# A change to a kernel

A Trainium2 kernel in raw Bass. Each change is traced through the code before it is run; then its result is given, and at the end why.

## The inputs

From the reference program:

~~~python
kernel_name = 'mk_lm_tower_d1_tok_ids256_r4_a0cb89'
~~~

The reference program's inputs, by name, type and shape:

~~~text
x: int32 [8, 512]
L0_tok_emb: float32 [64, 128]
L0_tok_W_upd: float32 [128, 128]
L0_tok_b_upd: float32 [128]
L0_tok_W_f: float32 [128, 128]
L0_tok_b_f: float32 [128]
L0_tok_decay_param: float32 [1]
L0_tok_norm_g: float32 [128]
L0_tok_norm_b: float32 [128]
L0_tok_cms_ln_g: float32 [4, 128]
L0_tok_cms_ln_b: float32 [4, 128]
L0_tok_cms_W1: float32 [4, 128, 512]
L0_tok_cms_b1: float32 [4, 512]
L0_tok_cms_W2: float32 [4, 512, 128]
L0_tok_cms_b2: float32 [4, 128]
L0_tok_head_W: float32 [128, 64]
L0_tok_head_b: float32 [64]
L0_attn_t: float32 [4]
L0_attn_w_qkv: float32 [64, 384]
L0_attn_mem_kv: float32 [2, 4, 32, 4]
L0_attn_w_out: float32 [128, 64]
L0_attn_b_out: float32 [64]
L0_attn_g_out: float32 [64]
L0_attn_g_pre: float32 [64]
L0_ffn_gamma: float32 [64]
L0_ffn_beta: float32 [64]
L0_ffn_Wr: float32 [64, 8]
L0_ffn_br: float32 [8]
L0_ffn_W1: float32 [8, 64, 128]
L0_ffn_b1: float32 [8, 128]
L0_ffn_W2: float32 [8, 128, 64]
L0_ffn_b2: float32 [8, 64]
~~~

## The kernel

This version passes the check below. Parts that the changes do not touch are left out, as marked.

~~~python
import concourse.bass as bass
from concourse import mybir
from contextlib import ExitStack
fp32 = mybir.dt.float32
fp32r = mybir.dt.float32r
i32 = mybir.dt.int32
u32 = mybir.dt.uint32
ALU = mybir.AluOpType
ACT = mybir.ActivationFunctionType
AX = mybir.AxisListType
P = 128
B, S, V = 8, 512, 64
NT = S // P
D, L = 128, 4
F = 4 * D // P
D2 = 64
HEADS, DH, NMEM = 4, 32, 4
E = 8
EPS = 1e-5
FREE = 1
SKEW = 4
REPEATS = 3
AHEAD = 5
SPREAD_BY_PE = 3
HALF = B // 2
HEAD_BANK = (7, 6)
HIDDEN_BANK = (0, 4)
EARLY_HEADS = 5
FIRST_LAP = -B - 1
W1_BANK = (0, 5, 4, 5)
POOL_ROWS = (3, 4, 5)
W2_ORDER = (3, 0, 1, 2)
TOKC = B
C_BUPD, C_BF, C_NG, C_NB = 0, 1, 2, 3
C_LNG, C_LNB, C_B2 = 4, 8, 12
C_B1 = 16
C_GPRE, C_GAMMA, C_BETA = 32, 33, 34
C_EB1 = 35
C_MK = 43
NCOL = 47
R_HEADB, R_BOUT, R_GOUT, R_BR, R_DECAY = 0, 64, 128, 192, 200
NROW = 201
# ... lines 43 to 49 stand in the diff
def place_ffn(j):
    return 2 * j + 5 if j < 3 else B + j
def q_bank(b):
    return 6 if b < 7 else 1
def product_bank(b):
    return 7 if b < 7 else 5
def ez_bank(b):
    return 6 if b < 5 else 1
def logits_bank(p):
    return 1 if p else 6
def gates_bank(b):
    return 1 if b else 2
GROUPS = ((0, 4), (4, 2), (6, 2))
GROUP_OF = (0, 0, 0, 0, 1, 1, 2, 2)
def spread_bank(n):
# ... lines 65 to 72 stand in the diff
    def inc(self, instruction):
        instruction.then_inc(self.semaphore, 1)
        self.n += 1
        return self.n
    def wait(self, value):
        self.engine.wait_ge(self.semaphore, value)
def build(nc, tok_in, emb_in, wupd_in, wf_in, w1_in, w2_in, headw_in, cols_in, rows_in, cons_in,
          wqkv_in, wout_in, memv_in, wr_in, ew1_in, ew2_in, eb2_in, out_hbm):
    ctx = ExitStack()
    with ctx:
        def sb(name, shape, dt=fp32):
            return ctx.enter_context(nc.sbuf_tensor(name, shape, dt))
        def sem(name):
            return ctx.enter_context(nc.semaphore(name))
        x = sb("x", [P, B, S])
        w_all = sb("w_all", [P, L, 2, F, 2, P])
        hid = sb("hid", [P, 2, F, S])
        hid_hi = sb("hid_hi", [P, 2, F, S], fp32r)
        hid_lo = sb("hid_lo", [P, 2, F, S], fp32r)
        xn = sb("xn", [P, 2, S])
        xn_hi = sb("xn_hi", [P, 2, S], fp32r)
        xn_lo = sb("xn_lo", [P, 2, S], fp32r)
        hh = sb("hh", [P, 2, B, NT * D2])
        cols = sb("cols", [P, NCOL])
        rows = sb("rows", [P, NROW])
# ... lines 98 to 107 left out
        scratch = sb("scratch", [P, 8, S])
        rstd_row = sb("rstd_row", [P, 4, S])
# ... lines 110 to 116 left out
        stack2 = cons[:, K_II:K_II + D2]
# ... lines 118 to 125 left out
        h1 = hh[:, 1, :, :]
# ... lines 127 to 154 left out
        qT = sb("qT", [P, 2, S])
# ... lines 156 to 163 left out
        KEXP = S + NMEM
# ... lines 165 to 182 left out
        kstat = sb("kstat", [P, 2, 6])
        R = B * NT
        zst1 = two_rows(ew1_raw[:, :], 0, S)
        lg, eq1, oh1, eq2, oh2, wgt = (scratch[:, n // 2, n % 2 * R * E:(n % 2 + 1) * R * E]
                                       .rearrange("p (r e) -> p r e", e=E) for n in range(6))
        w_pad = w_all[:, 0:2, :, :, :, :].rearrange("p l w f h n -> p (l w f h) n")
        top = sb("top", [P, 8, R])
        def group(p):
            first, count = GROUPS[p]
            return slice(first * NT, (first + count) * NT)
        def group_size(p):
            return GROUPS[p][1] * NT
        z_all = hid_hi[:, :, :, :].rearrange("p a f s -> p (a f s)")
        wT_all = hid_lo[:, :, :, :].rearrange("p a f s -> p (a f s)")
        NHG, NSLOT = 4, 6
        hw_hi = weights_space[:, 5120:5120 + NSLOT * S].bitcast(fp32r)
        hg = hid[:, 0, :, :]
        y_sb = scratch[:, 5:7, :]
        def hw(s):
            return hid[:, 1, s, :] if s < 4 else x[:, s - 4, :]
        def hw_lo(s):
            if s < 4:
                return (xn_hi, xn_lo)[s // 2][:, s % 2, :]
            return weights_space[:, 4096 + (s - 4) * S:4096 + (s - 3) * S].bitcast(fp32r)
# ... lines 207 to 212 stand in the diff
        ld_tok = [sem(f"ld_tok{c}") for c in range(TOKC)]
        own_dve, own_pool = sem("own_dve"), sem("own_pool")
        mhalf_set = sem("mhalf_set")
        embt_done, embt_copied = sem("embt_done"), sem("embt_copied")
        u_done, u_ready = sem("u_done"), sem("u_ready")
        tmem_done = sem("tmem_done")
        tanh_done = sem("tanh_done")
        tables_ready = sem("tables_ready")
        w1_scaled, w1_centred = sem("w1_scaled"), sem("w1_centred")
        w1_hi_ready, w1_lo_ready = sem("w1_hi_ready"), sem("w1_lo_ready")
        w2_hi_ready, w2_lo_ready = sem("w2_hi_ready"), sem("w2_lo_ready")
        folds_done, folds_ready = sem("folds_done"), sem("folds_ready")
        late_scaled, late_hi_ready = sem("late_scaled"), sem("late_hi_ready")
        wout_gained = sem("wout_gained")
        wqkv_ready, late_weights = sem("wqkv_ready"), sem("late_weights")
        onehot_dve, onehot_pool = sem("onehot_dve"), sem("onehot_pool")
        decay_done, looked_up = sem("decay_done"), sem("looked_up")
        decay_copied, scanned, pre_ready = sem("decay_copied"), sem("scanned"), sem("pre_ready")
        x_t, stats_ready, rstd_ready = sem("x_transposed"), sem("stats_ready"), sem("rstd_ready")
        rstd_stored, rstd_loaded = sem("rstd_stored"), sem("rstd_loaded")
        rstd_bc, normed, x_ready = sem("rstd_broadcast"), sem("normed"), sem("x_ready")
        x0_ready, memory_looked_up = sem("x0_ready"), sem("memory_looked_up")
        xhi_ready, xlo_ready = sem("xhi_ready"), sem("xlo_ready")
        mm1_done, gelu_done = sem("mm1_done"), sem("gelu_done")
# ... lines 237 to 259 left out
        hwlo_dve, hwlo_pool = sem("hwlo_dve"), sem("hwlo_pool")
        e2_done, y_done, y_copied = sem("e2_done"), sem("y_done"), sem("y_copied")
        yt_done, out_ready = sem("yt_done"), sem("out_ready")
        stored = [sem("stored0"), sem("stored1")]
        def per_tile(ap, width):
            return ap.unsqueeze(2).broadcast_to([P, NT, width])
        def tiles(ap, width=D2):
            return ap.rearrange("p (t c) -> p t c", c=width)
# ... lines 268 to 274 left out
        def _(sp):
            def load(name, dst, src):
                sp.dma_start(dst, src).then_inc(ld[name], 16)
            def load_tokens(c):
                piece = slice(c * (B * S // TOKC), (c + 1) * (B * S // TOKC))
                sp.dma_start(toks[:, piece], tok_in[piece].partition_broadcast(P)).then_inc(ld_tok[c], 16)
# ... lines 281 to 284 left out
            load("rows", rows[:, :], rows_in.partition_broadcast(P))
            load("wf", wf, wf_in)
            for c in range(3):
                load_tokens(c)
            load("w1", w1_raw.rearrange("p l n -> p (l n)"), w1_in)
            for c in range(3, 5):
                load_tokens(c)
            load("w2", w2_raw[:, :, :].rearrange("p l n -> p (l n)"), w2_in)
            for c in range(5, TOKC):
                load_tokens(c)
            load("headw", headw[:, :], headw_in)
            load("wqkv", wqkv_raw[:, :], wqkv_in)
            load("wout", wout[:, 0:D2], wout_in)
            load("memv", memv[:, :], memv_in)
            load("wr", wr_raw[:, :], wr_in)
            load("ew1", ew1_raw[:, :], ew1_in)
            load("ew2", ew2_raw[:, :, :].rearrange("p e n -> p (e n)"), ew2_in)
            load("eb2", eb2_raw[:, :], eb2_in)
            for j in range(SPREAD_BY_PE, L * B):
                slot = j % 4
                if j < SPREAD_BY_PE + L:
                    sp.wait_ge(w2_lo_ready, j - SPREAD_BY_PE + 1)
                sp.wait_ge(rstd_ready, B + j + 1)
                sp.dma_start(roots_hbm[slot].rearrange("(p t) -> p t", t=NT), rstd[:, slot, :]).then_inc(rstd_stored, 16)
                sp.wait_ge(rstd_stored, (j - SPREAD_BY_PE + 1) * 16)
# ... lines 310 to 319 stand in the diff
            own = Own(pool, own_pool)
            pool.memset(two[:, :], 2.0)
            pool.memset(eps_row[:, :], EPS)
            pool.memset(mhalf[:, :], -0.5).then_inc(mhalf_set, 1)
            def w2_lo(i):
                l = W2_ORDER[i]
                pool.wait_ge(w2_hi_ready, i + 1)
                pool.tensor_tensor(w_all[:, l, 1, :, 1, :].bitcast(fp32r),
                                   w2_raw[:, l, :].rearrange("p (f n) -> p f n", f=F),
                                   w_all[:, l, 1, :, 0, :], ALU.subtract).then_inc(w2_lo_ready, 1)
            def inverse_root_of_pair(n):
                pool.wait_ge(stats_ready, n + 2 + FREE)
                st, vi = stats6[:, n % 4:n % 4 + 2, :, :], var_in[:, n % 4:n % 4 + 2, :, :]
                own.inc(pool.tensor_tensor(vi[:, :, 0, :], st[:, :, :, 1], st[:, :, :, 4], ALU.subtract))
                v = own.inc(pool.tensor_tensor(vi[:, :, 1, :], st[:, :, :, 2], st[:, :, :, 5], ALU.add))
                own.wait(v)
                v = own.inc(pool.tensor_scalar(vi[:, :, 1, :], vi[:, :, 1, :], 4.0 / D, 4.0 * EPS, ALU.mult, ALU.add))
                own.inc(pool.tensor_tensor(vi[:, :, 0, :], vi[:, :, 0, :], vi[:, :, 0, :], ALU.mult))
                own.wait(v + 1)
                v = own.inc(pool.tensor_tensor(vi[:, :, 2, :], vi[:, :, 0, :], vi[:, :, 1, :], ALU.add))
                own.wait(v)
                half = mhalf[:, :].rearrange("p (k t) -> p k t", t=NT)
                v = own.inc(pool.tensor_tensor(vi[:, :, 0, :], vi[:, :, 2, :], half, ALU.pow))
                own.wait(v)
                twos = two[:, :].unsqueeze(1).broadcast_to([P, 2, NT])
                pool.tensor_tensor(rstd[:, n % 4:n % 4 + 2, :], vi[:, :, 0, :], twos, ALU.mult).then_inc(rstd_ready, 2)
            def inverse_root_of_row(n, slot):
                pool.wait_ge(stats_ready, n + 1 + FREE)
                st, vi = stats6[:, slot, :, :], var_in[:, slot, :, :]
                own.inc(pool.tensor_tensor(vi[:, 0, :], st[:, :, 1], st[:, :, 4], ALU.subtract))
                v = own.inc(pool.tensor_tensor(vi[:, 1, :], st[:, :, 2], st[:, :, 5], ALU.add))
                own.wait(v)
                v = own.inc(pool.tensor_scalar(vi[:, 1, :], vi[:, 1, :], 4.0 / D, 4.0 * EPS, ALU.mult, ALU.add))
                own.inc(pool.tensor_tensor(vi[:, 0, :], vi[:, 0, :], vi[:, 0, :], ALU.mult))
                own.wait(v + 1)
                v = own.inc(pool.tensor_tensor(vi[:, 2, :], vi[:, 0, :], vi[:, 1, :], ALU.add))
# ... lines 356 to 359 left out
            def one_hot(n):
                pool.wait_ge(ld_tok[n], 16)
                pool.tensor_scalar(onehot[:, n * S:(n + 1) * S], toks[:, n * S:(n + 1) * S], vocab_id, None,
# ... lines 363 to 383 left out
            def roots_of(b):
                pool.wait_ge(mv0_ready, b + 1)
                own.inc(pool.tensor_scalar(sr_in[:, b, 0, :], mv0[:, b, :, 1], EPS / 64e24, None, ALU.max))
                v = own.inc(pool.tensor_tensor(sr_in[:, b, 1, :], mv0[:, b, :, 1], eps_row[:, 0:NT], ALU.add))
                own.wait(v)
                half = mhalf[:, :].rearrange("p (k t) -> p k t", t=NT)
                pool.tensor_tensor(sr[:, b, :, :], sr_in[:, b, :, :], half, ALU.pow).then_inc(sr_ready, 1)
            def centred(b):
                if b >= 2:
                    pool.wait_ge(res_ready, b - 1)
                pool.tensor_tensor(tiles(xc[:, b % 2, :]), tiles(h0[:, b, :]), per_tile(mv0[:, b, :, 0], D2),
                                   ALU.subtract).then_inc(xc_ready, 1)
            def residual_base(b):
# ... lines 397 to 399 left out
                v = own.inc(pool.tensor_tensor(tiles(xc[:, b % 2, :]), tiles(xc[:, b % 2, :]),
                                               per_tile(sr[:, b, 1, :], D2), ALU.mult))
                own.wait(v)
                pool.tensor_tensor(h0[:, b, :], h0[:, b, :], xc[:, b % 2, :], ALU.add).then_inc(res_ready, 1)
# ... lines 404 to 408 left out
            def expert_norm(b, k):
# ... lines 410 to 412 left out
                v = own.inc(pool.tensor_tensor(vi[:, 1, :], st[:, :, 2], st[:, :, 5], ALU.add))
                own.wait(v)
                v = own.inc(pool.tensor_scalar(vi[:, 1, :], vi[:, 1, :], 4.0 / D2, 4.0 * EPS * EPS / (1.0 + EPS),
                                               ALU.mult, ALU.add))
                own.inc(pool.tensor_tensor(vi[:, 0, :], vi[:, 0, :], vi[:, 0, :], ALU.mult))
                own.inc(pool.tensor_tensor(vi[:, 2, :], st[:, :, 1], st[:, :, 4], ALU.add))
                own.wait(v + 1)
                v = own.inc(pool.tensor_tensor(vi[:, 1, :], vi[:, 1, :], vi[:, 0, :], ALU.add))
# ... lines 421 to 426 left out
                pool.tensor_tensor(s1_shift[:, k, :], vi[:, 2, :], s1[:, k, :], ALU.mult).then_inc(s1_ready, 1)
            for b in range(3):
                roots_of(b)
                centred(b)
                if b:
                    residual_base(b - 1)
            for m in range(FIRST_LAP, 0):
                a, e, f = m + 9, m + 6, m + 5
                if f >= 0:
                    expert_norm(f, f % 2)
                if a + 3 < B:
                    centred(a + 3)
                if e >= 0:
                    output_norm(e, e % 2)
                if a + 3 < B:
                    roots_of(a + 3)
                if a + 2 < B:
                    residual_base(a + 2)
            def hidden_lo(n):
                slot = n % NSLOT
                pool.wait_ge(hwhi_act, n + 1)
                pool.tensor_tensor(hw_lo(slot), hw(slot), hw_hi[:, slot * S:(slot + 1) * S].bitcast(fp32),
                                   ALU.subtract).then_inc(hwlo_pool, 1)
            for n in range(UNITS):
# ... lines 451 to 457 stand in the diff
        @block.scalar
        def _(act):
            act.preload_act_table(ACT.Gelu)
            act.wait_ge(ld["rows"], 16)
            act.activation(small[:, 0:1], rows[:, R_DECAY:R_DECAY + 1], ACT.Tanh, scale=0.5).then_inc(tanh_done, 1)
            def decays(n):
                act.wait_ge(decay_done, n + 1)
                if n >= 2:
                    act.wait_ge(scanned, n - 1 + FREE)
                act.activation(scratch[:, 2 + n % 2, :], bank[n % 2], ACT.Copy).then_inc(decay_copied, 1)
            def affine(n):
                act.wait_ge(normed, place_in(n) + 1 + FREE)
                act.activation(x[:, n, :], x[:, n, :], ACT.Identity, bias=cols[:, C_NB:C_NB + 1],
                               scale=cols[:, C_NG:C_NG + 1]).then_inc(x0_ready, 1)
            def w1_in(l):
                act.activation(scratch[:, 4 + l, :], w1_raw[:, l, :], ACT.Copy,
                               scale=cols[:, C_LNG + l:C_LNG + l + 1]).then_inc(w1_scaled, 1)
            def w2_hi(i):
                l = W2_ORDER[i]
                act.activation(w_all[:, l, 1, :, 0, :].bitcast(fp32r),
                               w2_raw[:, l, :].rearrange("p (f n) -> p f n", f=F), ACT.Copy).then_inc(w2_hi_ready, 1)
            def w1_hi(l):
                act.wait_ge(w1_centred, l + 1)
                act.activation(w_all[:, l, 0, :, 0, :].bitcast(fp32r),
                               bank[W1_BANK[l]].rearrange("p (f n) -> p f n", f=F),
                               ACT.Copy).then_inc(w1_hi_ready, 1)
# ... lines 484 to 508 left out
            def xhi(j):
                act.wait_ge(normed, place_ffn(j) + 1 + FREE)
                act.activation(xn_hi[:, j % 2, :], xn[:, j % 2, :], ACT.Copy).then_inc(xhi_ready, 1)
# ... lines 512 to 515 left out
            def hidden_hi_of(j, p):
                act.wait_ge(gelu_done, j * F + 2 * p + 2)
                act.activation(hid_hi[:, j % 2, 2 * p:2 * p + 2, :], hid[:, j % 2, 2 * p:2 * p + 2, :],
                               ACT.Copy).then_inc(hhi_ready, 1)
            def projection_scale():
                for n in ("wqkv", "wr"):
                    act.wait_ge(ld[n], 16)
                for dst, src, gain in ((wqkv_g[:, :], wqkv_raw[:, :], C_GPRE), (wr_g[:, :], wr_raw[:, :], C_GAMMA)):
                    act.activation(dst, src, ACT.Copy, scale=cols[:, gain:gain + 1]).then_inc(late_scaled, 1)
            def projections_hi():
                act.wait_ge(late_scaled, 2)
                act.activation(wqkv[:, 0, :], wqkv_g[:, :], ACT.Copy).then_inc(late_hi_ready, 1)
                act.activation(wr[:, 0, :], wr_g[:, :], ACT.Copy).then_inc(late_hi_ready, 1)
            def halves(ap, h):
                return ap[:, h * (E * P // 2):(h + 1) * (E * P // 2)]
            def expert_scale(h):
                if h == 0:
                    act.wait_ge(ld["ew1"], 16)
                act.activation(halves(ew1_g, h), halves(ew1_raw, h), ACT.Copy,
                               scale=cols[:, C_GAMMA:C_GAMMA + 1]).then_inc(late_scaled, 1)
            def first_layer_hi(h):
                act.wait_ge(late_scaled, 3 + h)
                act.activation(halves(ew1[:, 0, :], h), halves(ew1_g, h), ACT.Copy).then_inc(late_hi_ready, 1)
            def second_layer_hi():
                act.wait_ge(ld["ew2"], 16)
                act.activation(ew2[:, :, 0, :], ew2_raw[:, :, :], ACT.Copy).then_inc(late_hi_ready, 1)
            def expert_bias_hi():
                act.wait_ge(ld["eb2"], 16)
                act.activation(eb2_hi[:, :], eb2_raw[:, :], ACT.Copy).then_inc(late_hi_ready, 1)
            def z_hi(b, k):
                act.wait_ge(z_ready, b + 1)
                act.activation(tiles(zst[:, k, :], 2 * D2)[:, :, 0:D2].bitcast(fp32r), tiles(zf[:, k, :]),
                               ACT.Copy).then_inc(zhi_ready, 1)
# ... lines 549 to 579 left out
            def z_turned(b, k):
                act.wait_ge(z_t, b + 1)
                act.activation(zt[:, k, :], bank[4 * k], ACT.Copy).then_inc(zt_ready, 1)
            def exp_k(b, k):
                act.wait_ge(kmax_ready, b + 1)
                act.activation(kexp[:, k, 0:S], bank[4 * k + 1], ACT.Exp, bias=kstat[:, k, 1:2],
                               accum_out=kstat[:, k, 2:3])
                act.activation(kexp[:, k, S:S + NMEM], cols[:, C_MK:C_MK + NMEM], ACT.Exp,
# ... lines 588 to 591 left out
            def copy_v(b, k):
                act.wait_ge(qsub_ready, b + 1)
                act.activation(tiles(v_sb[:, k, :], P), qv_view[:, :, 1, :], ACT.Copy).then_inc(v_ready, 1)
            def k_turned(b, k):
                act.wait_ge(k_t, b + 1)
                act.activation(kT[:, k, :], bank[4 - 4 * k], ACT.Copy)
                act.activation(memT[0:NMEM, k, :], bank[4 * k + 1][0:NMEM, 0:P], ACT.Copy).then_inc(kt_ready, 1)
            def q_turned(b, k):
                act.wait_ge(q_t, b + 1)
                act.activation(qT[:, k, :], bank[q_bank(b)], ACT.Copy).then_inc(qt_ready, 1)
            def output_squares(b, k):
                act.wait_ge(o_done, b + 1)
                act.activation(tiles(osq[:, k, :]), o_view(b)[:, 0, :, :], ACT.Square).then_inc(osq_ready, 1)
            def ez_of(b, k):
# ... lines 606 to 608 left out
                for t in range(NT):
                    tile = slice(t * D2, (t + 1) * D2)
                    last = act.activation(ezf[:, k, tile], h1[:, b, :][:, tile], ACT.Identity,
                                          bias=s1_shift[:, k, t:t + 1], scale=s1[:, k, t:t + 1])
                last.then_inc(ez_ready, 1)
            def ez_hi(b, k):
                act.wait_ge(ez_ready, b + 1)
                act.activation(tiles(zst1[:, k, :], 2 * D2)[:, :, 0:D2].bitcast(fp32r),
                               tiles(ezf[:, k, :]), ACT.Copy).then_inc(ezhi_ready, 1)
            def expert_z_turned(b):
                act.wait_ge(ez_t, b + 1)
                act.activation(z_all[:, b * S:(b + 1) * S], bank[ez_bank(b)], ACT.Copy).then_inc(eza_ready, 1)
# ... lines 621 to 624 left out
            def copy_gates(b):
                act.wait_ge(gates_t, b + 1)
                act.activation(wT_all[:, b * S:(b + 1) * S], bank[gates_bank(b)], ACT.Copy,
# ... lines 628 to 632 left out
            for m in range(FIRST_LAP, 0):
                a, c, d, e, f = m + 9, m + 8, m + 7, m + 6, m + 5
                if e >= 0:
                    output_squares(e, e % 2)
                if c >= 0:
                    k_turned(c, c % 2)
                if a < B:
                    exp_k(a, a % 2)
                if m == -1:
                    act.preload_act_table(ACT.Gelu)
                if f >= 0:
                    ez_of(f, f % 2)
                    ez_hi(f, f % 2)
                if d >= 0:
                    q_turned(d, d % 2)
                if a < B:
                    exp_q(a, a % 2)
                if a + 2 < B:
                    z_hi(a + 2, a % 2)
                if m == -1:
                    gate(0)
                if 0 < a and a + 1 < B:
                    z_turned(a + 1, (a + 1) % 2)
                if f >= 0:
                    expert_z_turned(f)
                if m == -1:
                    copy_gates(0)
                if a < B:
# ... lines 661 to 667 stand in the diff
                               bias=eb1_fold[:, n % E:n % E + 1]).then_inc(eg_done, 1)
            def hidden_hi(n):
                slot = n % NSLOT
                act.wait_ge(hw_ready, n + 1)
                act.activation(hw_hi[:, slot * S:(slot + 1) * S], hw(slot), ACT.Copy).then_inc(hwhi_act, 1)
            for n in range(UNITS + SKEW + 2):
                m, u = divmod(n, E)
                if u == 4 and m + 5 < B:
                    ez_of(m + 5, (m + 5) % 2)
                if u == SKEW + 1 and n >= E:
                    copy_sum(m - 1)
                if n < UNITS:
                    gelu(n)
                if 1 <= n <= UNITS:
                    hidden_hi(n - 1)
                if u == 0 and 0 < m <= 3:
                    expert_z_turned(m + 4)
                if u == 5 and m + 5 < B:
                    ez_hi(m + 5, (m + 5) % 2)
                if n == 1:
                    q_turned(7, 1)
                if u == 0 and m + 6 < B:
                    output_squares(m + 6, m % 2)
                if u == 3 and m in (2, 4):
# ... lines 692 to 695 left out
        def _(dve):
            own = Own(dve, own_dve)
            for free in (stats_ready, normed, scanned, out_ready):
                dve.sem_inc(free, FREE)
# ... lines 700 to 703 left out
            v = own.inc(dve.tensor_scalar(uT, bank[7][:, 0:P], cols[:, C_BUPD:C_BUPD + 1], None, ALU.add))
# ... lines 705 to 709 left out
            own.inc(dve.tensor_scalar(small[:, 1:2], small[:, 0:1], 0.5, 0.5, ALU.mult, ALU.add))
            own.inc(dve.tensor_scalar(small[:, 2:3], small[:, 0:1], -0.5, 0.5, ALU.mult, ALU.add))
            v = own.inc(dve.tensor_scalar(small[:, 3:4], vocab_id, 0.0, None, ALU.is_equal))
            own.wait(v)
            v = own.inc(dve.scalar_tensor_tensor(small[:, 4:5], small[:, 2:3], small[:, 3:4], small[:, 1:2],
                                                 ALU.mult, ALU.add))
# ... lines 716 to 725 left out
            own.inc(dve.tensor_scalar(tab_full[:, 2, :], emb2, small[:, 7:8], None, ALU.add))
            v = own.inc(dve.tensor_scalar(tab_full[:, 1, :], bank[5][:, 0:P], small[:, 8:9], None, ALU.add))
# ... lines 728 to 732 left out
            def row_stats(slot, waited):
                dve.wait_ge(x_t, waited)
                for t in range(NT):
                    last = dve.bn_stats(stats6[:, slot, t, :], bank[TB][:, t * P:(t + 1) * P])
                last.then_inc(stats_ready, 1)
            def one_hot(n):
                dve.wait_ge(ld_tok[n], 16)
                dve.tensor_scalar(onehot[:, n * S:(n + 1) * S], toks[:, n * S:(n + 1) * S], vocab_id, None,
                                  ALU.is_equal).then_inc(onehot_dve, 1)
            def scan(n):
                dve.wait_ge(decay_copied, n + 1)
                dve.wait_ge(memory_looked_up, n + 1)
                dve.tensor_tensor_scan(x[:, n, :], scratch[:, 2 + n % 2, :], bank[2 + n % 2], 0.0,
                                       ALU.mult, ALU.add).then_inc(scanned, 1)
            def pre(n):
                dve.wait_ge(scanned, n + 1 + FREE)
                dve.wait_ge(looked_up, n + 1)
                dve.scalar_tensor_tensor(x[:, n, :], x[:, n, :], small[:, 9:10],
                                         bank[4], ALU.add, ALU.add).then_inc(pre_ready, 1)
# ... lines 752 to 762 left out
            for n in range(B):
# ... lines 764 to 773 left out
                if n == 7:
                    dve.wait_ge(folds_done, 1)
                    dve.tensor_tensor(eb1_fold[:, :], bank[5][:, L * F:L * F + E], cols[:, C_EB1:C_EB1 + E], ALU.add)
                    dve.tensor_tensor(br_fold[:, :], bank[5][:, L * F + E:L * F + 2 * E], rows[:, R_BR:R_BR + E], ALU.add)
                    dve.tensor_tensor(b1_fold[:, :], bank[5][:, 0:L * F], cols[:, C_B1:C_B1 + L * F],
                                      ALU.add).then_inc(folds_ready, 1)
# ... lines 780 to 800 left out
            def residual(j):
                dve.wait_ge(mm2_done, j + 1)
                dve.scalar_tensor_tensor(x[:, j % B, :], bank[YB + j % 2], cols[:, C_B2 + j // B:C_B2 + j // B + 1],
                                         x[:, j % B, :], ALU.add, ALU.add).then_inc(x_ready, 1)
# ... lines 805 to 820 left out
            def first_layer_lo(h):
                part = slice(h * (E * P // 2), (h + 1) * (E * P // 2))
                dve.wait_ge(late_hi_ready, 3 + h)
                dve.tensor_tensor(ew1[:, 1, part], ew1_g[:, part], ew1[:, 0, part].bitcast(fp32),
# ... lines 825 to 838 left out
            def expert_bias(v):
                own.wait(v)
                dve.tensor_tensor(eb2[0:4 * E, 0:D2], eb2_mix[:, :], eb2_hi[:, :].bitcast(fp32),
                                  ALU.add).then_inc(late_weights, 1)
            def row_moments(src, st, out):
# ... lines 844 to 846 left out
                for t in range(NT):
                    last = dve.bn_aggr(out[:, t, :], st[:, t, :])
                return last
            def head_moments(b):
                dve.wait_ge(h0_ready, b + 1)
                row_moments(tiles(h0[:, b, :]), st0[:, b, :, :], mv0[:, b, :, :]).then_inc(mv0_ready, 1)
            def z_of(b, k):
# ... lines 854 to 857 left out
                dve.tensor_tensor(tiles(zf[:, k, :]), tiles(xc[:, k, :]), per_tile(sr[:, b, 0, :], D2),
                                  ALU.mult).then_inc(z_ready, 1)
            def z_lo(b, k):
                dve.wait_ge(zhi_ready, b + 1)
                st = tiles(zst[:, k, :], 2 * D2)
                dve.tensor_tensor(st[:, :, D2:2 * D2].bitcast(fp32r), tiles(zf[:, k, :]), st[:, :, 0:D2],
                                  ALU.subtract).then_inc(zlo_ready, 1)
            def head_out(b):
                dve.wait_ge(head_done, b + 1)
                dve.tensor_tensor(tiles(h0[:, b, :]), tiles(bank[HEAD_BANK[b % 2]][:, 0:NT * D2]), row64(R_HEADB),
                                  ALU.add).then_inc(h0_ready, 1)
# ... lines 869 to 942 left out
            def softmaxes(b, k):
                dve.wait_ge(qexp_ready, b + 1)
                v = own.inc(dve.reduce_sum(qsum[:, k, :], q_by_head(b), AX.X))
                v_k = own.inc(dve.tensor_scalar(kstat[:, k, 4:5], kstat[:, k, 2:3], kstat[:, k, 3:4], float(DH) ** 0.5,
                                                ALU.add, ALU.mult))
# ... lines 948 to 958 left out
            def scaled_m(b, k, v):
                own.wait(v)
                dve.wait_ge(m_done, b + 1)
                dve.scalar_tensor_tensor(mx_sb[:, b % 4, :], bank[4 * k + 1][:, 2 * P:3 * P], kstat[:, k, 5:6],
                                         bout_share[:, :], ALU.mult, ALU.add).then_inc(m_ready, 1)
            def output_sums(b, k):
                dve.wait_ge(osq_ready, b + 1)
                dve.reduce_sum(osum[:, k, :], tiles(osq[:, k, :]), AX.X).then_inc(osum_ready, 1)
            def scaled_output(b, k):
                dve.wait_ge(r2_ready, b + 1)
                dve.wait_ge(res_ready, b + 1)
                for t in range(NT):
                    tile = slice(t * D2, (t + 1) * D2)
                    last = dve.scalar_tensor_tensor(h1[:, b, :][:, tile], o_view(b)[:, 1, t, :], r2[:, k, t:t + 1],
                                                    h0[:, b, :][:, tile], ALU.mult, ALU.add)
                last.then_inc(h1_ready, 1)
            def residual_moments(b, k):
                dve.wait_ge(h1_ready, b + 1)
                for t in range(NT):
                    last = dve.bn_stats(st1[:, k, t, :], tiles(h1[:, b, :])[:, t, :])
                last.then_inc(st1_ready, 1)
            def expert_z_lo(b, k):
                dve.wait_ge(ezhi_ready, b + 1)
                st = tiles(zst1[:, k, :], 2 * D2)
                dve.tensor_tensor(st[:, :, D2:2 * D2].bitcast(fp32r), tiles(ezf[:, k, :]), st[:, :, 0:D2],
# ... lines 984 to 990 left out
            def take_logits(p):
# ... lines 992 to 994 left out
                chain(dve.tensor_tensor(l, parts[:, :, 0, :], br_fold[:, :].unsqueeze(1).broadcast_to([P, group_size(p), E]),
                                        ALU.add))
                dve.tensor_tensor(l, parts[:, :, 1, :], l, ALU.add).then_inc(logits_taken, 1)
# ... lines 998 to 1012 left out
            def second_max(p, v):
# ... lines 1014 to 1016 left out
                chain(dve.scalar_tensor_tensor(l, o1, -3e38, l, ALU.mult, ALU.add))
# ... lines 1018 to 1029 left out
            def weights(p, v):
# ... lines 1031 to 1033 left out
                own.inc(dve.tensor_tensor(total, o1, o2, ALU.add))
# ... lines 1035 to 1037 left out
                own.inc(dve.tensor_tensor(w, w, total, ALU.add))
# ... lines 1039 to 1078 left out
                    scaled_output(e, e % 2)
                if a + 2 < B:
                    z_lo(a + 2, a % 2)
                if e >= 0:
                    residual_moments(e, e % 2)
                if m == -2:
                    take_logits(0)
                if m == -1:
                    v = weights(0, v)
                    gates_out(0, v)
                if m == -2:
                    v = first_max(0)
                if a == 1:
                    head_out(7)
                if a < 3:
                    head_moments(a + 5)
            def dve_job(n):
                slot = n % NSLOT
                dve.wait_ge(eg_done, n + 1)
                dve.wait_ge(wb_done, n + 1)
                dve.tensor_tensor(hw(slot), hg[:, n % NHG, :], bank[spread_bank(n)],
                                  ALU.mult).then_inc(hw_ready, 1)
            def hidden_lo(n):
                slot = n % NSLOT
                dve.wait_ge(hwhi_act, n + 1)
# ... lines 1104 to 1111 stand in the diff
                    output_sums(m + 6, m % 2)
                if u == 7 and m + 6 < B:
                    residual_moments(m + 6, m % 2)
                if n < UNITS:
                    dve_job(n)
                if m in (1, 3):
                    p = (m + 1) // 2
                    if u == 2:
                        take_logits(p)
                    if u == 3:
                        v = first_max(p)
                if u == 0 and n >= 2 * E:
                    output(m - 2)
                if m in (2, 4):
                    p = m // 2
                    if u == 0:
                        v = first_hot(p, v)
                    if u == 2:
                        v = second_max(p, v)
                    if u == 3:
                        v = second_hot(p, v)
                    if u == 5:
                        v = weights(p, v)
                    if u == 6:
                        gates_out(p, v)
                if u == 6 and m + 6 < B:
# ... lines 1138 to 1144 stand in the diff
            def mm(out, lhsT, rhs, start=True, stop=True):
                return pe.matmul(out, lhsT, rhs, start=start, stop=stop)
            pe.wait_ge(ld["cons"], 16)
            pe.wait_ge(ld["emb"], 16)
            pe.transpose(bank[6][:, 0:P], emb2, ident).then_inc(embt_done, 1)
            pe.wait_ge(ld["wupd"], 16)
            pe.wait_ge(embt_copied, 1)
            mm(bank[7][:, 0:P], wupd, embT).then_inc(u_done, 1)
            pe.wait_ge(ld["wf"], 16)
            pe.wait_ge(ld["cols"], 16)
            pe.wait_ge(u_ready, 2)
            mm(bank[4][:, 0:1], centre, cols[:, C_BF:C_BF + 1])
            mm(bank[5][:, 0:P], uT, wf).then_inc(tmem_done, 1)
            def turn(src, ready, count, n, every_fourth=False):
                pe.wait_ge(ready, count)
                pe.wait_ge(stats_ready, n + FREE)
                fourths = src.rearrange("p (q t) -> p t q", t=NT)
                for t in range(NT):
                    part = fourths[:, t, :] if every_fourth else src[:, t * P:(t + 1) * P]
                    last = pe.transpose(bank[TB][:, t * P:(t + 1) * P], part, ident)
                last.then_inc(x_t, 1)
            def broadcast(slot, n):
                pe.wait_ge(rstd_ready, n + 1)
                pe.wait_ge(normed, n + FREE)
                for t in range(NT):
                    last = pe.transpose(bank[BB][:, t * P:(t + 1) * P], rstd[:, slot, t:t + 1].broadcast_to([P, P]), ident)
                last.then_inc(rstd_bc, 1)
            def look_up(n):
                row = onehot[:, n * S:(n + 1) * S]
# ... lines 1174 to 1179 left out
                mm(bank[n % 2], tab[:, 0, :], row).then_inc(decay_done, 1)
                if n >= 2:
                    pe.wait_ge(scanned, n - 1 + FREE)
                mm(bank[2 + n % 2], tab[:, 1, :], row).then_inc(memory_looked_up, 1)
            def look_up_embedding(n):
                if n >= 1:
                    pe.wait_ge(pre_ready, n)
                mm(bank[4], tab[:, 2, :], onehot[:, n * S:(n + 1) * S]).then_inc(looked_up, 1)
            def keep_clock_at(n, to):
                for _ in range(REPEATS):
                    mm(to[:, 2 * L * F:S], tab[:, 2, :], onehot[:, n * S + 2 * L * F:(n + 1) * S])
            def bias_fold(l):
                for f in range(F):
                    last = mm(bank[5][:, l * F + f:l * F + f + 1], w1_raw[:, l, f * P:(f + 1) * P],
                              cols[:, C_LNB + l:C_LNB + l + 1])
            def centre_w1(l):
# ... lines 1196 to 1204 left out
                mm(bank[W1_BANK[l]], centre, scratch[:, 4 + l, :]).then_inc(w1_centred, 1)
            def expert_fold(experts, router=False):
                beta = cols[0:D2, C_BETA:C_BETA + 1]
                first = L * F
                for e in experts:
                    last = mm(bank[5][:, first + e:first + e + 1], ew1_raw[0:D2, e * P:(e + 1) * P], beta)
                if router:
                    last = mm(bank[5][:, first + E:first + 2 * E], beta.broadcast_to([D2, P]), wr_raw[0:D2, :])
                    last.then_inc(folds_done, 1)
            for _ in range(2):
                mm(bank[3][:, 0:448], ident, cons[:, 0:448])
# ... lines 1216 to 1219 left out
            for n in range(1, B):
# ... lines 1221 to 1228 left out
                if n == 7:
                    pe.wait_ge(scanned, 7 + FREE)
# ... lines 1231 to 1256 left out
            def up(j):
                pe.wait_ge(xlo_ready, j + 1)
                for f in range(F):
# ... lines 1260 to 1263 left out
                    mm(bank[f], hi, xn_hi[:, j % 2, :], stop=False)
                    mm(bank[f], hi, xn_lo[:, j % 2, :], start=False, stop=False)
                    mm(bank[f], lo, xn_hi[:, j % 2, :], start=False).then_inc(mm1_done, 1)
            def down(j):
# ... lines 1268 to 1275 left out
                for f in range(F):
# ... lines 1277 to 1280 left out
                    mm(bank[YB + j % 2], hi, hid_hi[:, j % 2, f, :], start=f == 0, stop=False)
                    mm(bank[YB + j % 2], hi, hid_lo[:, j % 2, f, :], start=False, stop=False)
                    last = mm(bank[YB + j % 2], lo, hid_hi[:, j % 2, f, :], start=False, stop=f == F - 1)
                last.then_inc(mm2_done, 1)
            def head(b):
# ... lines 1286 to 1288 left out
                for t in range(NT):
                    last = mm(bank[HEAD_BANK[b % 2]][:, t * D2:(t + 1) * D2], x[:, b, t * P:(t + 1) * P], headw[:, :])
                last.then_inc(head_done, 1)
            for j in range(L * B):
# ... lines 1293 to 1305 left out
                if j == L * B - EARLY_HEADS:
                    pe.wait_ge(ld["headw"], 16)
                    pe.wait_ge(normed, B + SPREAD_BY_PE + FREE)
                if j == L * B - EARLY_HEADS + 1:
                    pe.wait_ge(stats_ready, B * (L + 1) + FREE)
# ... lines 1311 to 1314 left out
            def turn_z(src, dst):
                for t in range(NT):
                    last = pe.transpose(dst[:, t * P:(t + 1) * P], src[:, t * P:(t + 1) * P], ident)
                return last
# ... lines 1319 to 1331 left out
            def keys(b, k):
# ... lines 1333 to 1336 left out
                mm(kb, wqkv[:, 0, P:2 * P], zt[:, k, :], stop=False)
                mm(kb, wqkv[:, 1, P:2 * P], zt[:, k, :], start=False).then_inc(k_done, 1)
            def queries_and_values(b, k):
# ... lines 1340 to 1342 left out
                for t in range(NT):
                    for h in range(2):
                        w = wqkv[:, h, :].rearrange("p (c n) -> p c n", c=3)[:, 0:3:2, :]
                        last = mm(qv_view[:, t, :, :], zt[:, k, t * P:(t + 1) * P], w, start=h == 0, stop=h == 1)
                last.then_inc(qv_done, 1)
            def k_transposes(b, k):
# ... lines 1349 to 1352 left out
                pe.transpose(bank[4 * k + 1][0:NMEM, 0:P], kexp[:, k, S:S + NMEM], ident).then_inc(k_t, 1)
            def context(b, k):
# ... lines 1355 to 1357 left out
                for t in range(NT):
                    mm(cb, v_sb[:, k, t * P:(t + 1) * P], kT[:, k, t * P:(t + 1) * P], start=t == 0, stop=False)
                mm(cb, memv[:, :], memT[0:NMEM, k, :], start=False).then_inc(ctx_done, 1)
            def q_transposes(b, k):
# ... lines 1362 to 1364 left out
                for t in range(NT):
                    last = pe.transpose(to[:, t * P:(t + 1) * P], q_sb[:, b, t * P:(t + 1) * P], ident)
                last.then_inc(q_t, 1)
                turned["q"] += 1
            def projected_context(b, k):
                pe.wait_ge(ctm_ready, b + 1)
                mm(bank[4 * k + 1][:, 2 * P:3 * P], ctm[:, k, :], wout[:, :]).then_inc(m_done, 1)
            def keep_clock(c):
                spare = bank[4 - 4 * (c % 2)]
                for _ in range(REPEATS):
                    mm(spare, wqkv[:, 0, P:2 * P], zt[:, 1 - c % 2, :])
            def attend(b, k):
# ... lines 1377 to 1380 left out
                for t in range(NT):
                    last = mm(o_view(b)[:, :, t, :], qT[:, k, t * P:(t + 1) * P],
                              mx_sb[:, b % 4, :].rearrange("p (w c) -> p w c", w=2))
                last.then_inc(o_done, 1)
# ... lines 1385 to 1389 left out
            def logits(p):
                wait_turned()
                to = bank[logits_bank(p)]
                for r in range(group_size(p)):
                    s0 = (GROUPS[p][0] * NT + r) * P
                    last = mm(to[:, r * 2 * E:(r + 1) * 2 * E], z_all[:, s0:s0 + P],
                              wr[:, :, :].rearrange("p h e -> p (h e)"))
                last.then_inc(router_done, 1)
                turned["logits"] += 1
            def turn_gates(b):
# ... lines 1400 to 1404 left out
                for t in range(NT):
                    last = pe.transpose(to[:, t * P:(t + 1) * P], w_pad[:, b * NT + t, :], ident)
                last.then_inc(gates_t, 1)
# ... lines 1408 to 1445 left out
                if m == -2:
                    logits(0)
                if a == 0:
                    head(6)
            def row_of(buf, n):
                return buf[:, n // E * S:(n // E + 1) * S]
            def hidden(n):
                e = n % E
                if n >= 2:
                    pe.wait_ge(eg_done, n - 1)
                mm(bank[HIDDEN_BANK[n % 2]], ew1[:, 0, e * P:(e + 1) * P], row_of(z_all, n), stop=False)
                mm(bank[HIDDEN_BANK[n % 2]], ew1[:, 1, e * P:(e + 1) * P], row_of(z_all, n), start=False).then_inc(e1_done, 1)
            def spread_gates(n):
                e = n % E
                if n == 2 * E:
                    pe.wait_ge(h1_ready, B)
                if n >= 2 and n != 2 * E:
                    pe.wait_ge(hw_ready, last_use(n, spread_bank) + 1)
                mm(bank[spread_bank(n)], sel[:, e:e + 1].broadcast_to([P, P]), row_of(wT_all, n)).then_inc(wb_done, 1)
            def bias_sum(n):
                b = n // E
                if b >= 2:
                    pe.wait_ge(out_ready, b - 1 + FREE)
                mm(bank[6 + b % 2], eb2[:, :], row_of(wT_all, n), stop=False)
# ... lines 1470 to 1488 stand in the diff
            hidden(1)
            for n in range(UNITS + SKEW + 4):
                m, u = divmod(n, E)
                if 2 <= n < UNITS:
                    hidden(n)
                if n < UNITS:
                    if u == 0:
                        pe.wait_ge(gates_copied, m + 1)
                    if n == 0:
                        wait_turned()
                    if n == E + SKEW:
                        pe.wait_ge(h1_ready, 7)
                    spread_gates(n)
                if u == SKEW and m < B:
                    bias_sum(m * E)
                if u == 4 and m + 1 < B:
                    turn_gates(m + 1)
                if n == 0:
                    q_transposes(7, 1)
                if SKEW <= n < UNITS + SKEW:
                    second_products(n - SKEW)
                if u == SKEW + 3 and n >= E:
                    turn_sum(m - 1)
                if n == 7:
# ... lines 1513 to 1517 left out
def kernel(**inputs):
# ... lines 1519 to 1544 left out
    arrays = {
        "tokens": a["x"].reshape(B * S),
# ... lines 1547 to 1567 left out
    out = nc.dram_tensor("out", (B, S, D2), fp32, kind="ExternalOutput").ap()
# ... lines 1569 to 1571 left out
~~~

## The check

Each version is built for the chip and then run in the instruction-level simulator with its race detector on. The run must end, and the outputs must be finite and agree with the reference within bounds. A version can fail by a data race, a semaphore race, a deadlock, NaN or inf, wrong values, a read of memory that it has not written, or a refusal by the build. The simulator fills memory that was never written with NaN and refuses most reads of bytes that still belong to an earlier tile. The race detector takes semaphore waits and drains, with what follows from them, as order. Queue order serves between TensorE's matmuls and transposes, except in the row-tile case below; on another engine it does not order a compute instruction's write after an earlier compute instruction's read, whatever the distance. It also counts as data races, when nothing orders them, two engines on one PSUM bank and 32-partition quadrant, reads included; two matmuls from different row tiles of one tiling mode into one bank and quadrant; and two Pool instructions in which different Q7 cores both read or both write the same 16 partitions, the cores being counted from each operand's start partition. A wait on an engine's compute instruction covers its earlier compute instructions. Most reads of SBUF or PSUM bytes last written under another tensor's name are refused, padding included.

## Change 1, to the kernel above

~~~diff
--- before.py
+++ after.py
@@ -43,7 +43,6 @@
 K_ID, K_CEN, K_BLK, K_II, K_BACK8, K_VOC, K_SEL, K_HALF = 0, 128, 256, 384, 448, 456, 457, 465
 NCON = 466
 LO_BY_DVE = (0, 2, 4, 6)
-LO_BY_POOL = tuple(e for e in range(E) if e not in LO_BY_DVE)
 UNITS = B * E
 def place_in(n):
     return n if n < 4 else 2 * n - 4
@@ -65,8 +64,10 @@
     return (2, 3)[n % 2] if n < 2 * E else (2, 3, 5)[(n - 2 * E + 2) % 3]
 def last_use(n, bank_of):
     return max(k for k in range(n) if bank_of(k) == bank_of(n))
-def units_before(n, of):
-    return n // E * len(of) + sum(e < n % E for e in of)
+def lo_by_dve(n):
+    return n % E in LO_BY_DVE or n == UNITS - 1
+def units_by_dve(n):
+    return sum(lo_by_dve(k) for k in range(n))
 class Own:
     def __init__(self, engine, semaphore):
         self.engine, self.semaphore, self.n = engine, semaphore, 0
@@ -207,6 +208,10 @@
         ps = ctx.enter_context(nc.psum_tensor("ps", [P, 8, 512], fp32))
         bank = [ps[:, n, :] for n in range(8)]
         YB, TB, BB = 4, 6, 7
+        def parts_of_row(b):
+            return (slice(0, S),) if b < B - 1 else (slice(0, S // 2), slice(S // 2, S))
+        def sum_bank(b):
+            return bank[6 + b % 2] if b < B - 1 else bank[6]
         ld = {n: sem("ld_" + n) for n in
               ("cons", "cols", "rows", "emb", "wupd", "wf", "w1", "w2", "headw", "wqkv", "wout",
                "memv", "wr", "ew1", "ew2", "eb2")}
@@ -310,10 +315,12 @@
                 sp.wait_ge(normed, B + j - 3 + FREE)
                 sp.dma_start(rstd_row[:, slot, :], roots_hbm[slot].partition_broadcast(P)).then_inc(rstd_loaded, 16)
             for b in range(B):
-                sp.wait_ge(out_ready, b + 1 + FREE)
                 dst = out_hbm[b, :, :].rearrange("(t p) c -> p t c", p=P)
-                sp.dma_start(dst, tiles(h1[:, b, :])).then_inc(stored[b % 2], 16)
-            sp.wait_ge(stored[0], 16 * (B // 2))
+                for k, part in enumerate(parts_of_row(b)):
+                    t = slice(part.start // P, part.stop // P)
+                    sp.wait_ge(out_ready, b + k + 1 + FREE)
+                    sp.dma_start(dst[:, t, :], tiles(h1[:, b, :])[:, t, :]).then_inc(stored[(b + k) % 2], 16)
+            sp.wait_ge(stored[0], 16 * (B // 2 + 1))
             sp.wait_ge(stored[1], 16 * (B // 2))
         @block.gpsimd
         def _(pool):
@@ -451,7 +458,7 @@
                 m, u = divmod(n, E)
                 if u == 0 and m + 5 < B:
                     expert_norm(m + 5, (m + 5) % 2)
-                if u in LO_BY_POOL:
+                if not lo_by_dve(n):
                     hidden_lo(n)
                 if u == 4 and m + 6 < B:
                     output_norm(m + 6, m % 2)
@@ -661,7 +668,8 @@
                     copy_v(a, a % 2)
             def copy_sum(b):
                 act.wait_ge(y_done, b + 1)
-                act.activation(y_sb[:, b % 2, :], bank[6 + b % 2], ACT.Copy).then_inc(y_copied, 1)
+                for part in parts_of_row(b):
+                    act.activation(y_sb[:, b % 2, part], bank[6 + b % 2][:, part], ACT.Copy).then_inc(y_copied, 1)
             def gelu(n):
                 act.wait_ge(e1_done, n + 1)
                 act.activation(hg[:, n % NHG, :], bank[HIDDEN_BANK[n % 2]], ACT.Gelu,
@@ -1104,8 +1112,10 @@
                 dve.tensor_tensor(hw_lo(slot), hw(slot), hw_hi[:, slot * S:(slot + 1) * S].bitcast(fp32),
                                   ALU.subtract).then_inc(hwlo_dve, 1)
             def output(b):
-                dve.wait_ge(yt_done, b + 1)
-                dve.tensor_tensor(h1[:, b, :], bank[6 + b % 2][:, 0:NT * D2], h1[:, b, :], ALU.add).then_inc(out_ready, 1)
+                for k, part in enumerate(parts_of_row(b)):
+                    half = slice(part.start * D2 // P, part.stop * D2 // P)
+                    dve.wait_ge(yt_done, b + k + 1)
+                    dve.tensor_tensor(h1[:, b, half], sum_bank(b)[:, half], h1[:, b, half], ALU.add).then_inc(out_ready, 1)
             for n in range(UNITS + E + 1):
                 m, u = divmod(n, E)
                 if u == 4 and m + 6 < B:
@@ -1138,7 +1148,7 @@
                     scaled_output(m + 6, m % 2)
                 if u == 5 and m + 5 < B:
                     expert_z_lo(m + 5, (m + 5) % 2)
-                if 1 <= n <= UNITS and (n - 1) % E in LO_BY_DVE:
+                if 1 <= n <= UNITS and lo_by_dve(n - 1):
                     hidden_lo(n - 1)
         @block.tensor
         def _(pe):
@@ -1470,19 +1480,20 @@
             def second_products(n):
                 b, e, slot = n // E, n % E, n % NSLOT
                 w = ew2[:, e, :, :].rearrange("p h n -> p (h n)")
-                if e in LO_BY_DVE:
-                    pe.wait_ge(hwlo_dve, units_before(n + 1, LO_BY_DVE))
+                if lo_by_dve(n):
+                    pe.wait_ge(hwlo_dve, units_by_dve(n + 1))
                 else:
-                    pe.wait_ge(hwlo_pool, units_before(n + 1, LO_BY_POOL))
+                    pe.wait_ge(hwlo_pool, n + 1 - units_by_dve(n + 1))
                 mm(bank[6 + b % 2], w, hw_hi[:, slot * S:(slot + 1) * S], start=False, stop=False)
                 last = mm(bank[6 + b % 2], w, hw_lo(slot), start=False, stop=e == E - 1)
                 if e == E - 1:
                     last.then_inc(y_done, 1)
             def turn_sum(b):
-                pe.wait_ge(y_copied, b + 1)
-                for t in range(NT):
-                    last = mm(bank[6 + b % 2][:, t * D2:(t + 1) * D2], y_sb[:, b % 2, t * P:(t + 1) * P], stack2)
-                last.then_inc(yt_done, 1)
+                for k, part in enumerate(parts_of_row(b)):
+                    pe.wait_ge(y_copied, b + k + 1)
+                    for t in range(part.start // P, part.stop // P):
+                        last = mm(sum_bank(b)[:, t * D2:(t + 1) * D2], y_sb[:, b % 2, t * P:(t + 1) * P], stack2)
+                    last.then_inc(yt_done, 1)
             pe.wait_ge(late_weights, 4)
             pe.wait_ge(m_ready, B)
             hidden(0)
~~~

### Trace

**Step 1. Hunks in order.**
- Constants: `LO_BY_POOL` is removed.
- Helpers: `units_before` gives way to `lo_by_dve(n)` and `units_by_dve(n)`; unit 63 moves to the DVE.
- New `parts_of_row(b)` splits row 7 into columns 0:256 and 256:512. `sum_bank(b)` gives bank 6 for row 7, and 6 + b % 2 otherwise.
- SP: the store is split for row 7, with waits on `out_ready` of b+k+2. `stored[(b+k)%2]` is incremented, and the final waits are 80 and 64.
- Pool: `hidden_lo` is chosen by `not lo_by_dve(n)`.
- ACT: `copy_sum` copies bank 7 to `y_sb[:, 1, part]` in two pieces for row 7, each incrementing `y_copied`.
- DVE: `output` handles row 7 in two pieces, reading `sum_bank(7)`, touching `h1`, waiting on `yt_done`.
- DVE: `hidden_lo(n - 1)` is gated by `lo_by_dve`.
- PE: `second_products` waits are recomputed, and `turn_sum` runs in two pieces into `sum_bank`.

**Step 2. Do the low-half counts agree?** For n=0, `lo_by_dve(0)` holds and the PE waits for `hwlo_dve` ≥ 1. For n=1 the Pool works, and 2 − 1 = 1. For n=29 (e=5), the DVE count over 0..29 is 4·3 + 3 = 15 and the Pool count is 15. For n=62, `units_by_dve(63)` = 32. For n=63 it is 33. The DVE loop reaches n=64, calls `hidden_lo(63)` under `1 <= n <= UNITS`, and makes the 33rd increment. The Pool makes 31 increments, and its last waiter is n=61: 62 − 31 = 31. The counts match.

**Step 3. Is unit 63's low write safe on the DVE?** Its slot is 63 % 6 = 3, so the target is `xn_lo[:, 1, :]`. The previous writer was the Pool for unit 57, and the reader was `second_products(57)`. `dve_job(63)` waits for `wb_done` ≥ 64. That is `spread_gates(63)`, issued in PE iteration 63, after `second_products(58)` of iteration 62. The matmul for unit 57 completes before it, because PE matmuls complete in program order. That matmul had itself waited for the Pool's increment. The line `dve.wait_ge(wb_done, n + 1)` closes this.

**Step 4. May row 7's turned sum overwrite bank 6 while `output(6)` reads it?** `output(6)` runs in DVE iteration 64 and reads bank 6. `turn_sum(7)` runs at PE iteration 71 and waits for `y_copied` ≥ 8. The eighth increment comes from ACT `copy_sum(7)`, which waits for `y_done` ≥ 8. That comes from `second_products(63)`, which waits for `hwlo_dve` ≥ 33. `hidden_lo(63)` stands at the end of DVE iteration 64, after `output(6)`, so the wait covers it. The chain orders the read before the write. It also orders ACT's earlier bank 6 read, `copy_sum(6)` at ACT iteration 61.

**Step 5. Can this chain deadlock?** `output(6)` needs `yt_done` ≥ 7, given by `turn_sum(6)` at PE iteration 63. That needs `y_copied` ≥ 7 from ACT iteration 61, which needs `second_products(55)` at PE iteration 59. The PE reaches `second_products(63)` only at iteration 67. No cycle appears.

**Step 6. Row 7 copies on ACT.** ACT reads bank 7, columns 0:256, then 256:512. Meanwhile `turn_sum(7)` piece 0 writes bank 6. Before the change the turned sum went back into bank 7, and the second copy would have met it there. The bank switch separates ACT from the PE. `y_sb[:, 1, 0:256]` is read by the PE only after `y_copied` ≥ 8, and the other half after 9. The bytes match the tiles t=0,1 and t=2,3.

**Step 7. The two pieces of `turn_sum(7)` against `output(7)`.** The PE sequence is:
- wait for `y_copied` ≥ 8; write bank 6 columns 0:64 and 64:128; `yt_done` becomes 8;
- wait for `y_copied` ≥ 9; write bank 6 columns 128:192 and 192:256; `yt_done` becomes 9.

The DVE sequence, at iteration 72, is:
- wait for `yt_done` ≥ 8; read `sum_bank(7)[:, 0:128]`, which is bank 6; `out_ready` rises;
- wait for `yt_done` ≥ 9; read bank 6 columns 128:256.

Is the DVE's first read ordered with the PE's second write? The PE's only wait there is `y_copied` ≥ 9. Its ninth increment is ACT's second copy, which depends on `y_done` and nothing that the DVE does in `output(7)`. The DVE's first read starts at `yt_done` ≥ 8, before the second piece need be done. No semaphore joins them in either direction.

**Step 8. Do disjoint columns save it?** Both accesses cover 128 partitions: `stack2` is a moving operand 64 columns wide and the `y_sb` slice supplies 128 output partitions. All four quadrants of bank 6 are shared. The Trainium skill's PSUM page says that a TensorE write and a VectorE read in one bank and quadrant collide even at disjoint columns, without the hardware arbitrating. The check counts the pair as a data race.

**Step 9. Could timing or other lines order it?** ACT issues its copies back to back, so the PE's second piece may start close to the first piece's end, just when the DVE wakes. `sum_bank(7)` returns bank 6 for both values of k, so no second bank is used. The printed `output` and `turn_sum` are complete, and no later unseen line stands between the two PE pieces.

**Step 10. Stores.** `out_ready` starts at 1 and reaches 8 after row 6, 9 after piece 0 and 10 after piece 1. SP waits for 9 and 10 for row 7. `stored[0]` gets rows 0, 2, 4, 6 and piece 1: 80. `stored[1]` gets rows 1, 3, 5 and piece 0: 64. The slices t=0:2 and t=2:4 match DVE columns 0:128 and 128:256. Both final waits are full totals.

**Step 11. Weighing.** Counts, slots and the hand-over of bank 6 from row 6 hold. The open fault is in row 7: the DVE reads bank 6 for piece 0 while the PE may write piece 1 into that same bank, with nothing ordering them. The values would probably be right in the simulator, as the columns are disjoint, so the race report is expected first.

Verdict before the run: it fails with a data race (chance of passing: 4 in 100).

### Result

The version failed with a data race.

~~~text
PsumBankConflict: PSUM bank conflict (core 0): DVE READ(ps) and the earlier PE WRITE(ps) both use PSUM bank 6, partitions 0-31, and nothing orders them: the earlier instruction is PE instruction #1828 and engine DVE is only synchronized with PE instructions through #1826.
Prior Instruction I-6243 :  PE Matmult out=[dt.float32@ps_set+3264:[[4096, 128], [1, 64]]] in=[dt.float32@cons_set+384:[[466, 128], [1, 64]], dt.float32@scratch_set+3456:[[4096, 128], [1, 128]]] start_tensor_calc=True stop_tensor_calc=True tile_size=(128, 128) tile_position=(0, 0)  update:S[yt_done]++1
Current Instruction I-3559 : DVE TensorTensor wait:S[yt_done]>=8 out=[dt.float32@hh_set+3840:[[4096, 128], [1, 128]]] in=[dt.float32@ps_set+3072:[[4096, 128], [1, 128]], dt.float32@hh_set+3840:[[4096, 128], [1, 128]]] op=AluOpType.add  update:S[out_ready]++1
~~~

## Trying a fix

Step 7 found it: PE #1828, columns 192:256 of bank 6 (`ps_set+3264`), has no order with the DVE read at `yt_done` >= 8. Piece 1 needs another bank; bank 7 serves, because `y_copied` >= 9 covers both ACT copies out of it.

~~~diff
--- before.py
+++ after.py
@@ -211,6 +211,6 @@
         def parts_of_row(b):
             return (slice(0, S),) if b < B - 1 else (slice(0, S // 2), slice(S // 2, S))
-        def sum_bank(b):
-            return bank[6 + b % 2] if b < B - 1 else bank[6]
+        def sum_bank(b, k):
+            return bank[6 + b % 2] if b < B - 1 else bank[6 + k]
         ld = {n: sem("ld_" + n) for n in
               ("cons", "cols", "rows", "emb", "wupd", "wf", "w1", "w2", "headw", "wqkv", "wout",
@@ -1116,5 +1116,5 @@
                     half = slice(part.start * D2 // P, part.stop * D2 // P)
                     dve.wait_ge(yt_done, b + k + 1)
-                    dve.tensor_tensor(h1[:, b, half], sum_bank(b)[:, half], h1[:, b, half], ALU.add).then_inc(out_ready, 1)
+                    dve.tensor_tensor(h1[:, b, half], sum_bank(b, k)[:, half], h1[:, b, half], ALU.add).then_inc(out_ready, 1)
             for n in range(UNITS + E + 1):
                 m, u = divmod(n, E)
@@ -1493,5 +1493,5 @@
                     pe.wait_ge(y_copied, b + k + 1)
                     for t in range(part.start // P, part.stop // P):
-                        last = mm(sum_bank(b)[:, t * D2:(t + 1) * D2], y_sb[:, b % 2, t * P:(t + 1) * P], stack2)
+                        last = mm(sum_bank(b, k)[:, t * D2:(t + 1) * D2], y_sb[:, b % 2, t * P:(t + 1) * P], stack2)
                     last.then_inc(yt_done, 1)
             pe.wait_ge(late_weights, 4)
~~~

The DVE reads piece 0 in bank 6 while the PE writes piece 1 in bank 7. Piece 0 still avoids ACT's second copy, and piece 1 starts only after both copies of bank 7. Its start flag harms nothing, since the accumulated sum has been copied. No count changes, and the DVE reads piece 1 at `yt_done` >= 9. The remaining risk is a second fault elsewhere in the change that the first report hid; the counts of steps 2 and 10 hold, so it is small. Chance of passing: 94 in 100.

The patched version passed the check.

The patched version passed, which confirms that bank 7 for piece 1 removes the conflict and that no second fault stood behind it in this check; it was not run on a chip. The patch cures the fault and gives up nothing of the split. Another place to mend is `turn_sum`: a wait for `out_ready` ≥ 9 before piece 1 would order the pair, but would give up its overlap with the read of piece 0.

## Why change 1 failed

The deciding rule is in the check and on the Trainium skill's PSUM page: TensorE and VectorE may not be in one bank and quadrant unordered, even at disjoint columns.

Before the change a row had one turned sum and one `output`. The only increment of `yt_done` came after the row's last tile, so no TensorE write of that row was left to meet the DVE's read.

By the same page an actual overlap on a chip raises `PSUM_COLLISION` and mostly returns wrong data to the reader.

The trace in hindsight. The forecast was right. Steps 7 and 8 decided it, and they hold. Step 9's back-to-back copies on ACT were an estimate of timing on which the finding did not depend. Step 4's order for bank 6 from row 6 follows from printed lines; the patched version still puts piece 0 there with no added wait, and it passed.

To carry over. When a PSUM result is split into pieces so that VectorE or ScalarE can read one while TensorE writes the next, check that the pieces lie in different banks or different 32-partition quadrants, or that waits order the read and the next write; disjoint columns of one bank and quadrant do not suffice.
